# Hand-over of the K/V ring and score banks between images: ones columns moved to GpSimd, with a new semaphore for VectorE and TensorE

A Trainium2 kernel in raw Bass, reviewed for correctness before it was run.

## The reference

~~~python
import numpy as np
import jax
import jax.numpy as jnp
def _softmax(x, axis=-1):
    return jax.nn.softmax(x, axis=axis)
def _gelu(x):
    return jax.nn.gelu(x, approximate=True)
def _silu(x):
    return jax.nn.silu(x)
def _sigmoid(x):
    return jax.nn.sigmoid(x)
def _layernorm(x, axis=-1, eps=1e-5):
    m = jnp.mean(x, axis=axis, keepdims=True)
    v = jnp.var(x, axis=axis, keepdims=True)
    return (x - m) / jnp.sqrt(v + eps)
def _scatter_add(tgt, idx, src, axis=0):
    return tgt.at[idx].add(src)
def _segment_sum(src, seg, n):
    return jax.ops.segment_sum(src, seg, n)
kernel_name = 'mk_conv_preact_d1_conv_nchw256_46dfaa'
def setup_inputs(seed: int = 0):
    np.random.seed(seed)
    _w = jnp.asarray
    def _rec_inputs():
        import jax
        import jax.numpy as jnp
        _gk = jax.random.key(seed)
        x = -0.000125 + 0.9999 * jax.random.normal(jax.random.fold_in(_gk, 1), (8, 256, 128, 128), jnp.float32)
        return x
    x = _rec_inputs()
    def _L0_conv_setup():
        import jax, jax.numpy as jnp
        import numpy as np
        N_FEATS = 256
        N_HEAD = 8
        EPS_LN = 1e-05
        def sine_pos_embed(h, w, num_pos_feats, dtype=jnp.float32):
            eps = 1e-06
            scale = 2.0 * np.pi
            temperature = 10000.0
            y = (jnp.arange(1, h + 1, dtype=dtype) / (h + eps) * scale)[:, None, None]
            x = (jnp.arange(1, w + 1, dtype=dtype) / (w + eps) * scale)[None, :, None]
            dim_t = jnp.arange(num_pos_feats, dtype=dtype)
            dim_t = temperature ** (2.0 * jnp.floor(dim_t / 2.0) / num_pos_feats)
            def interleave(t):
                return jnp.stack((jnp.sin(t[..., 0::2]), jnp.cos(t[..., 1::2])), axis=-1).reshape(t.shape[:-1] + (num_pos_feats,))
            py = jnp.broadcast_to(interleave(y / dim_t), (h, w, num_pos_feats))
            px = jnp.broadcast_to(interleave(x / dim_t), (h, w, num_pos_feats))
            return jnp.concatenate((py, px), axis=-1)
        def _ln(t, g, b, eps=EPS_LN):
            mu = jnp.mean(t, axis=-1, keepdims=True)
            var = jnp.var(t, axis=-1, keepdims=True)
            return (t - mu) * jax.lax.rsqrt(var + eps) * g + b
        key = jax.random.key(seed)
        ks = jax.random.split(key, 4)
        b, c, h, w = (8, N_FEATS, 128, 128)
        d_k = c // N_HEAD
        s = 0.02
        return dict(x=jax.random.normal(ks[0], (b, c, h, w), jnp.float32), Wq=jax.random.normal(ks[1], (c, c), jnp.float32) * s, bq=jnp.zeros((c,), jnp.float32), Wk=jax.random.normal(ks[2], (c, c), jnp.float32) * s, bk=jnp.zeros((c,), jnp.float32), Wv=jax.random.normal(ks[3], (c, c), jnp.float32) * s, bv=jnp.zeros((c,), jnp.float32), gK=jnp.ones((N_HEAD, d_k), jnp.float32), bK=jnp.zeros((N_HEAD, d_k), jnp.float32), gV=jnp.ones((N_HEAD, d_k), jnp.float32), bV=jnp.zeros((N_HEAD, d_k), jnp.float32), g_ln=jnp.ones((c,), jnp.float32), b_ln=jnp.zeros((c,), jnp.float32))
    _L0_conv_all = _L0_conv_setup()
    _L0_conv_in = {k: v for k, v in _L0_conv_all.items() if k in ('Wq', 'bq', 'Wk', 'bk', 'Wv', 'bv', 'gK', 'bK', 'gV', 'bV', 'g_ln', 'b_ln', )}
    del _L0_conv_all
    return {
        "x": x,
        "L0_conv_Wq": _L0_conv_in["Wq"],
        "L0_conv_bq": _L0_conv_in["bq"],
        "L0_conv_Wk": _L0_conv_in["Wk"],
        "L0_conv_bk": _L0_conv_in["bk"],
        "L0_conv_Wv": _L0_conv_in["Wv"],
        "L0_conv_bv": _L0_conv_in["bv"],
        "L0_conv_gK": _L0_conv_in["gK"],
        "L0_conv_bK": _L0_conv_in["bK"],
        "L0_conv_gV": _L0_conv_in["gV"],
        "L0_conv_bV": _L0_conv_in["bV"],
        "L0_conv_g_ln": _L0_conv_in["g_ln"],
        "L0_conv_b_ln": _L0_conv_in["b_ln"],
    }
def reference(x, L0_conv_Wq, L0_conv_bq, L0_conv_Wk, L0_conv_bk, L0_conv_Wv, L0_conv_bv, L0_conv_gK, L0_conv_bK, L0_conv_gV, L0_conv_bV, L0_conv_g_ln, L0_conv_b_ln):
    import jax
    import jax.numpy as jnp
    def _L0_conv_ref(x, Wq, bq, Wk, bk, Wv, bv, gK, bK, gV, bV, g_ln, b_ln):
        import jax, jax.numpy as jnp
        import numpy as np
        N_FEATS = 256
        N_HEAD = 8
        EPS_LN = 1e-05
        def sine_pos_embed(h, w, num_pos_feats, dtype=jnp.float32):
            eps = 1e-06
            scale = 2.0 * np.pi
            temperature = 10000.0
            y = (jnp.arange(1, h + 1, dtype=dtype) / (h + eps) * scale)[:, None, None]
            x = (jnp.arange(1, w + 1, dtype=dtype) / (w + eps) * scale)[None, :, None]
            dim_t = jnp.arange(num_pos_feats, dtype=dtype)
            dim_t = temperature ** (2.0 * jnp.floor(dim_t / 2.0) / num_pos_feats)
            def interleave(t):
                return jnp.stack((jnp.sin(t[..., 0::2]), jnp.cos(t[..., 1::2])), axis=-1).reshape(t.shape[:-1] + (num_pos_feats,))
            py = jnp.broadcast_to(interleave(y / dim_t), (h, w, num_pos_feats))
            px = jnp.broadcast_to(interleave(x / dim_t), (h, w, num_pos_feats))
            return jnp.concatenate((py, px), axis=-1)
        def _ln(t, g, b, eps=EPS_LN):
            mu = jnp.mean(t, axis=-1, keepdims=True)
            var = jnp.var(t, axis=-1, keepdims=True)
            return (t - mu) * jax.lax.rsqrt(var + eps) * g + b
        b, c, h, w = x.shape
        d_k = c // N_HEAD
        n = h * w
        pos = sine_pos_embed(h, w, c // 2, dtype=x.dtype).reshape(1, n, c)
        xs = jnp.transpose(x, (0, 2, 3, 1)).reshape(b, n, c)
        qk_in = xs + pos
        def proj(t, W, bias):
            return (t @ W.T + bias).reshape(b, n, N_HEAD, d_k).transpose(0, 2, 1, 3)
        q = proj(qk_in, Wq, bq)
        k = proj(qk_in, Wk, bk)
        v = proj(xs, Wv, bv)
        k = _ln(k, gK[None, :, None, :], bK[None, :, None, :])
        v = _ln(v, gV[None, :, None, :], bV[None, :, None, :])
        scores = jnp.einsum('bhnd,bhne->bhde', k, v) / n
        out = jnp.einsum('bhnd,bhde->bhne', q, scores)
        out = out.transpose(0, 2, 1, 3).reshape(b, n, c)
        out = out + out
        out = _ln(out, g_ln, b_ln)
        return jnp.transpose(out.reshape(b, h, w, c), (0, 3, 1, 2))
    def _gn(v, G=32, eps=1e-5):
        B_, C_, H_, W_ = v.shape
        g = v.reshape(B_, G, C_ // G, H_, W_)
        m = jnp.mean(g, axis=(2, 3, 4), keepdims=True)
        s = jnp.var(g, axis=(2, 3, 4), keepdims=True)
        return ((g - m) / jnp.sqrt(s + eps)).reshape(v.shape)
    def _ln_c(v, eps=1e-6):
        m = jnp.mean(v, axis=1, keepdims=True)
        s = jnp.var(v, axis=1, keepdims=True)
        return (v - m) / jnp.sqrt(s + eps)
    def _ln_t(v, eps=1e-5):
        m = jnp.mean(v, axis=-1, keepdims=True)
        s = jnp.var(v, axis=-1, keepdims=True)
        return (v - m) / jnp.sqrt(s + eps)
    def _to_tokens(v):
        B_, C_, H_, W_ = v.shape
        return v.reshape(B_, C_, H_ * W_).transpose(0, 2, 1)
    def _from_tokens(t, like):
        B_, C_, H_, W_ = like.shape
        return t.transpose(0, 2, 1).reshape(B_, C_, H_, W_)
    x = x + _L0_conv_ref(_gn(x), L0_conv_Wq, L0_conv_bq, L0_conv_Wk, L0_conv_bk, L0_conv_Wv, L0_conv_bv, L0_conv_gK, L0_conv_bK, L0_conv_gV, L0_conv_bV, L0_conv_g_ln, L0_conv_b_ln)
    return x
_drawn_inputs = setup_inputs
def setup_inputs(seed=0):
    import zlib
    import numpy as np
    out = dict(_drawn_inputs(seed))
    spreads = {'L0_conv_bq': (0.0, 0.1),
     'L0_conv_bk': (0.0, 0.1),
     'L0_conv_bv': (0.0, 0.1),
     'L0_conv_gK': (1.0, 0.2),
     'L0_conv_bK': (0.0, 0.1),
     'L0_conv_gV': (1.0, 0.2),
     'L0_conv_bV': (0.0, 0.1),
     'L0_conv_g_ln': (1.0, 0.2),
     'L0_conv_b_ln': (0.0, 0.1)}
    factors = {}
    for name, (base, spread) in spreads.items():
        noise = np.random.default_rng([zlib.crc32(name.encode()), seed]).standard_normal(out[name].shape)
        drawn = base * np.exp(spread * noise) if base else spread * noise
        out[name] = jnp.asarray(drawn.astype(out[name].dtype))
    for name, factor in factors.items():
        out[name] = (out[name] * factor).astype(out[name].dtype)
    return out
~~~

## The kernel before

This version passed the check below.

Parts that the change does not touch are left out, as marked.

~~~python
from contextlib import ExitStack
import concourse.bass as bass
from concourse import mybir
ALU = mybir.AluOpType
ACT = mybir.ActivationFunctionType
F32 = mybir.dt.float32
F16 = mybir.dt.float16
AX = mybir.AxisListType
P = 128
B = 8
C = 256
CH = C // P
W = 128
ROWS = 128
NPIX = ROWS * W
HEADS = 8
DK = C // HEADS
HPC = HEADS // CH
GTILES = 4
GPIX = GTILES * W
GROUPS = ROWS // GTILES
PAIRS = 2 * GROUPS
UNIT = 2 * GPIX
UNITS = NPIX // UNIT
SPARE = 1
SLOTS = UNITS + SPARE
NUNITS = B * UNITS
HALF = ROWS // 2
EPS = 1e-5
KVR = 4
VROW = C + 1 + C + 1
WBOUND = 64.0
MBOUND = 32768.0
CONSTS = [("ident", P), ("lrot", P), ("lone", P), ("mask", P), ("blk8", P), ("pos", 2 * P), ("sel", HALF), ("ones", P)]
CAT = {}
# ... lines 36 to 39 left out
NCONST = _at
def sweep(eng, body, b):
    for g in (0, 1):
        body(b, g, g)
    with eng.Fori(0, (GROUPS - 4) // 2) as i:
        body(b, 2 * i + 2, 0)
        body(b, 2 * i + 3, 1)
    for g in (GROUPS - 2, GROUPS - 1):
        body(b, g, g % 2)
def ends(g):
    return (isinstance(g, int) and g == 0, isinstance(g, int) and g == GROUPS - 1)
def build(nc, x, Wq, bq, Wk, bk, Wv, bv, gK, bK, gV, bV, g_ln, b_ln, consts, y):
    with ExitStack() as ctx:
        def sb(name, shape, dt=F32):
            return ctx.enter_context(nc.sbuf_tensor(name, shape, dt))
        def sem(name):
            return ctx.enter_context(nc.semaphore(name))
# ... lines 57 to 75 left out
        lo = [sb(f"lo{i}", [P, CH, GPIX], F16) for i in range(2)]
        kv = [sb(f"kv{i}", [P, 2, VROW]) for i in range(KVR)]
        sq = [sb(f"sq{i}", [P, 2 * 2 * C]) for i in range(2)]
        kaug = [sb(f"kaug{i}", [P, 2, C]) for i in range(2)]
        ssum = sb("ssum", [P, 4, 2 * 2 * HEADS])
        std = sb("std", [P, 4, 2 * 2 * HEADS])
        rstd = sb("rstd", [P, 4, 2 * 2 * HEADS])
        stats = sb("stats", [P, CH, GROUPS, 6])
        obn = sb("obn", [P, 2, GTILES, 6])
        otmp = sb("otmp", [P, 2, 3, GTILES])
# ... lines 86 to 99 left out
        max_all = sb("max_all", [P, 8])
        zero16 = sb("zero16", [P, P + 1], F16)
        mmean = sb("mmean", [P, 4])
        z = [s[:].rearrange("p (t c) -> p t c", t=GTILES) for s in sq]
        wout = [t[:].rearrange("p a b -> p (a b)")[:, 0:CH * GPIX].rearrange("p (c t) -> p c t", c=CH) for t in kv[0:2]]
        flat = xr[:].rearrange("p s c t -> p (s c t)")
        def temp(i, n):
# ... lines 107 to 117 left out
        bq_rep = temp(10, CH * P).rearrange("p (j d) -> p j d", j=CH)
        m_cent = [u[0][:].rearrange("p c t -> p (c t)")[:, 0:3 * C].rearrange("p (m c) -> p m c", m=3)][0]
        s_gain = u[1][:].rearrange("p c t -> p (c t)")[:, 0:CH * P].rearrange("p (j d) -> p j d", j=CH)
        ps = ctx.enter_context(nc.psum_tensor("ps", [P, 8, 512], F32))
        kv_ps = [ps[:, 2 * i:2 * i + 2, :] for i in range(2)]
        o_ps = [ps[:, 2 * i:2 * i + 2, :].rearrange("p a (t c) -> p (a t) c", t=2) for i in range(2)]
        s_ps = [ps[:, 4 + j, 0:P + 1] for j in range(CH)]
        t_ps = [ps[:, 4 + 2 * i:6 + 2 * i, :] for i in range(2)]
        def const(name):
            a, b_ = CAT[name]
            return cst[:, a:b_]
        ident = const("ident")
        pos = const("pos").rearrange("p (c t) -> p c t", c=CH)
        params_loaded = sem("params_loaded")
        loaded = [sem(f"loaded{i}") for i in range(2)]
        stored = [sem(f"stored{i}") for i in range(2)]
        setup_dve = sem("setup_dve")
        setup_pe = sem("setup_pe")
        setup_pool = sem("setup_pool")
        max_ready = sem("max_ready")
        wc_ready = sem("wc_ready")
        lmat_ready = sem("lmat_ready")
        ring_free = sem("ring_free")
        stats_done = sem("stats_done")
        gn_dve = sem("gn_dve")
        gn_pe = sem("gn_pe")
        gn_act = sem("gn_act")
        u_ready = sem("u_ready")
        hi_ready = sem("hi_ready")
        lo_ready = sem("lo_ready")
        kv_proj = sem("kv_proj")
        kv_evac = sem("kv_evac")
        squared = sem("squared")
        summed = sem("summed")
        std_ready = sem("std_ready")
        rstd_ready = sem("rstd_ready")
        k_scaled = sem("k_scaled")
        scored = sem("scored")
        sums_done = sem("sums_done")
        mix_dve = sem("mix_dve")
        mix_pe = sem("mix_pe")
        o_ready = sem("o_ready")
        obn_ready = sem("obn_ready")
        ovar_step = sem("ovar_step")
        ovar_ready = sem("ovar_ready")
        ostd_ready = sem("ostd_ready")
        orstd_ready = sem("orstd_ready")
        z_ready = sem("z_ready")
        t_ready = sem("t_ready")
        w_ready = sem("w_ready")
        y_ready = sem("y_ready")
        x_dram = x.rearrange("b (c p) (k r) w -> b k p c (r w)", p=P, k=UNITS)
        y_dram = y.rearrange("b (c p) (k r) w -> b k p c (r w)", p=P, k=UNITS)
        def slot(n):
            return n % SLOTS
        def x_group(b, g, parity):
            s = slot(UNITS * b + (g - parity) // 2)
            t = slice(parity * GPIX, (parity + 1) * GPIX)
            if isinstance(s, int):
                return xr[:, s, :, t]
            return xr[:, bass.ds(s, 1), :, t].rearrange("p a c t -> p (a c) t")
        def wait_parts_free(eng, b, phase, g):
            if phase == 0:
                if not (isinstance(g, int) and g < 2):
                    eng.wait_ge(kv_proj, PAIRS * b + 2 * g - 2)
            elif isinstance(g, int) and g < 2:
                eng.wait_ge(kv_proj, PAIRS * b + PAIRS)
            else:
                eng.wait_ge(o_ready, GROUPS * b + g - 1)
        block = ctx.enter_context(nc.Block())
        @block.sync
        def _(sp):
            def load(n, par):
                if not isinstance(n, int) or n >= 2:
                    sp.wait_ge(loaded[par], (n - par) // 2 * 16)
                s = slot(n)
                if isinstance(n, int):
                    sp.dma_start(xr[:, s, :, :], x_dram[n // UNITS, n % UNITS]).then_inc(loaded[par], 16)
                else:
# ... lines 197 to 199 left out
            def store(m, par):
                sp.wait_ge(y_ready, 2 * m + 2)
                s = slot(m)
                if isinstance(m, int):
                    sp.dma_start(y_dram[m // UNITS, m % UNITS], xr[:, s, :, :]).then_inc(stored[par], 16)
                else:
# ... lines 206 to 208 left out
            def store_and_refill(m, par):
                store(m, par)
                sp.wait_ge(stored[1 - par], ((m - 1) // 2 + 1) * 16 if isinstance(m, int) else
                           ((m - 1 - (1 - par)) // 2) * 16 + 16)
                load(m - 1 + SLOTS, (par - 1 + SLOTS) % 2)
            sp.dma_start(cst[:], consts).then_inc(params_loaded, 16)
            for dst, src in ((wk_in, Wk), (wv_in, Wv), (wq_in, Wq)):
                sp.dma_start(dst, src.rearrange("(j p) c -> p j c", p=P)).then_inc(params_loaded, 16)
            for i, src in enumerate((bk, bv)):
                sp.dma_start(bias_in[:, i * C:(i + 1) * C], src.rearrange("(a c) -> a c", a=1).partition_broadcast(P)
                             ).then_inc(params_loaded, 16)
            for i, src in enumerate((gV, bV)):
                sp.dma_start(gv_in[:, i * C:(i + 1) * C],
                             src.rearrange("h d -> (h d)").rearrange("(a c) -> a c", a=1).partition_broadcast(P)
                             ).then_inc(params_loaded, 16)
            for i, src in enumerate((gK.rearrange("h d -> (h d)"), bK.rearrange("h d -> (h d)"), bq, g_ln, b_ln)):
                sp.dma_start(cols[:, i, :], src.rearrange("(j p) -> p j", p=P), allow_slow_non_contiguous=True
                             ).then_inc(params_loaded, 16)
            sp.wait_ge(ring_free, 1)
            for n in range(SLOTS):
                load(n, n % 2)
            store(0, 0)
            steps = NUNITS - SLOTS
            with sp.Fori(0, steps // 2) as i:
                store_and_refill(2 * i + 1, 1)
                store_and_refill(2 * i + 2, 0)
            for m in range(steps // 2 * 2 + 1, steps + 1):
                store_and_refill(m, m % 2)
            for m in range(steps + 1, NUNITS):
                store(m, m % 2)
            sp.wait_ge(stored[0], NUNITS // 2 * 16)
            sp.wait_ge(stored[1], NUNITS // 2 * 16)
        @block.vector
        def _(dve):
            step = [0]
            def link(ins):
                step[0] += 1
                ins.then_inc(setup_dve, 1)
                dve.wait_ge(setup_dve, step[0])
            dve.wait_ge(params_loaded, 16 * 13)
            dve.tensor_copy(sel[:], const("sel"))
            dve.tensor_copy(ones_hl[:], const("ones"))
            dve.memset(m_hi[:], 0.0)
            dve.memset(zero16[:], 0.0)
            for t in kaug:
                dve.memset(t[:], 1.0)
            for t in kv:
                dve.memset(t[:], 1.0)
            dve.memset(eps[:], EPS)
            dve.wait_ge(setup_pe, 1)
            link(dve.tensor_copy(wt, ps[:, 0:CH, :]))
            wt_h = wt.rearrange("p c (h d) -> p c h d", d=DK)
            hm = small[:, 0:32].rearrange("p (c h) -> p c h", c=CH)
            link(dve.tensor_reduce(hm, wt_h, AX.X, ALU.add))
            link(dve.tensor_scalar(small[:, 0:32], small[:, 0:32], -1.0 / DK, None, ALU.mult))
            for c in range(CH):
                ins = dve.tensor_tensor(wc[:, c, :].rearrange("p (h d) -> p h d", d=DK), wt_h[:, c],
                                        hm[:, c, :].unsqueeze(2).broadcast_to([P, 16, DK]), ALU.add)
            link(ins)
            bias_h = bias_in.rearrange("p (h d) -> p h d", d=DK)
            link(dve.tensor_reduce(small[:, 0:16], bias_h, AX.X, ALU.add))
            link(dve.tensor_scalar(small[:, 0:16], small[:, 0:16], -1.0 / DK, None, ALU.mult))
            link(dve.tensor_tensor(bias_c.rearrange("p (h d) -> p h d", d=DK), bias_h,
                                   small[:, 0:16].unsqueeze(2).broadcast_to([P, 16, DK]), ALU.add))
            link(dve.memset(small[:], 0.0))
            def absmax(col, src):
                return dve.tensor_reduce(small[:, col:col + 1], src, AX.XY, ALU.max, apply_absolute_value=True)
            absmax(0, wc)
            absmax(1, wq_in)
            for col, src in ((2, cols[:, 0:1, :]), (3, cols[:, 1:2, :]), (6, cols[:, 2:3, :])):
                absmax(col, src)
            absmax(4, gv_in[:, 0:C].rearrange("p (a c) -> p a c", a=1))
            link(absmax(5, gv_in[:, C:2 * C].rearrange("p (a c) -> p a c", a=1)))
            link(dve.tensor_tensor(small[:, 1:2], small[:, 1:2], small[:, 6:7], ALU.max))
            dve.tensor_copy(max_in[:], small[:, 0:8]).then_inc(max_ready, 1)
            dve.wait_ge(setup_pool, 1)
            link(dve.tensor_scalar(small[:, 8:16], max_all[:], 1e-12, None, ALU.max))
            link(dve.scalar_tensor_tensor(small[:, 16:17], small[:, 10:11], float(DK) ** 0.5, small[:, 11:12], ALU.mult, ALU.add))
            link(dve.scalar_tensor_tensor(small[:, 17:18], small[:, 12:13], float(DK) ** 0.5, small[:, 13:14], ALU.mult, ALU.add))
            link(dve.tensor_scalar(small[:, 16:18], small[:, 16:18], 1e-3, None, ALU.max))
            link(dve.tensor_tensor(small[:, 18:19], small[:, 16:17], small[:, 17:18], ALU.mult))
            link(dve.tensor_tensor(small[:, 19:20], small[:, 18:19], small[:, 9:10], ALU.mult))
            link(dve.reciprocal(small[:, 20:21], small[:, 8:9]))
            link(dve.reciprocal(small[:, 21:22], small[:, 19:20]))
            link(dve.tensor_scalar(small[:, 22:23], small[:, 20:21], WBOUND, None, ALU.mult))
            link(dve.tensor_scalar(small[:, 23:24], small[:, 21:22], MBOUND / (2 * DK), None, ALU.mult))
# ... lines 295 to 320 left out
            dve.wait_ge(setup_pe, 3)
            for j in range(CH):
                dve.tensor_scalar(wql[:, j, :], ps[:, 5 + j, 0:C], small[:, 24:25], None, ALU.mult)
                ins = dve.tensor_scalar(bql[:, j, :], ps[:, 5 + j, C:C + P], small[:, 24:25], None, ALU.mult)
            link(ins)
            dve.drain().then_inc(ring_free, 1)
            def unit_stats(b, k, par):
                n = UNITS * b + k
                dve.wait_ge(loaded[par], (n - par) // 2 * 16 + 16)
                for h in range(2):
                    xg = x_group(b, 2 * k + h, h)
                    for c in range(CH):
                        if isinstance(k, int):
                            dst = stats[:, c, 2 * k + h, :]
                        else:
                            dst = stats[:, c, bass.ds(2 * k + h, 1), :].rearrange("p a s -> p (a s)")
                        ins = dve.bn_stats(dst, xg[:, c, :])
                ins.then_inc(stats_done, 1)
            def group_norm(b):
                G = 8
                dve.wait_ge(stats_done, UNITS * b + UNITS)
                dve.memset(mmean[:, 3:4], 0.0)
                for c in range(CH):
                    ins = dve.bn_aggr(mv[:, c, :], stats[:, c].rearrange("p g s -> p (g s)"))
                ins.then_inc(gn_dve, 1)
                dve.wait_ge(gn_pe, 2 * b + 1)
                dve.tensor_copy(gmean[:], ps[:, 0, 0:CH]).then_inc(gn_dve, 1)
                dve.wait_ge(gn_dve, G * b + 2)
                dve.tensor_tensor(gdev[:], mv[:, :, 0], gmean[:], ALU.subtract).then_inc(gn_dve, 1)
                dve.wait_ge(gn_dve, G * b + 3)
                dve.tensor_tensor(gsq[:], gdev[:], gdev[:], ALU.mult).then_inc(gn_dve, 1)
                dve.wait_ge(gn_dve, G * b + 4)
                dve.tensor_tensor(gvar[:], gsq[:], mv[:, :, 1], ALU.add).then_inc(gn_dve, 1)
                dve.wait_ge(gn_act, b + 1)
                dve.reciprocal(grstd[:], gstd[:]).then_inc(gn_dve, 1)
                dve.wait_ge(gn_dve, G * b + 6)
            def group_shift(b):
                G = 8
                dve.scalar_tensor_tensor(gshift[:], gmean[:], -1.0, grstd[:], ALU.mult, ALU.mult).then_inc(gn_dve, 1)
                dve.wait_ge(y_ready, GROUPS * b)
                for t in kv[0:2]:
                    dve.memset(t[:].rearrange("p t (a c) -> p (t a) c", a=2)[:, 0:4, C:C + 1], 1.0)
                dve.wait_ge(gn_dve, G * b + 7)
                for c in range(CH):
                    ins = dve.tensor_scalar(posb[:, c, :], pos[:, c, :], gshift[:, c:c + 1], None, ALU.add)
                ins.then_inc(gn_dve, 1)
                dve.wait_ge(gn_dve, G * b + 8)
            def normalise(b, g, par):
                H = 2 * GROUPS * b + g
                if not (isinstance(g, int) and g < 2):
                    dve.wait_ge(hi_ready, H - 1)
                xg = x_group(b, g, par)
                for c in range(CH):
                    ins = dve.tensor_scalar(u[par][:, c, :], xg[:, c, :], gmean[:, c:c + 1], grstd[:, c:c + 1],
                                            ALU.subtract, ALU.mult)
                ins.then_inc(u_ready, 1)
            def low_part(b, g, par):
                H = 2 * GROUPS * b + g
                dve.wait_ge(hi_ready, H + 1)
                wait_parts_free(dve, b, 0, g)
                dve.tensor_tensor(lo[par][:], u[par][:], hi[par][:], ALU.subtract).then_inc(lo_ready, 1)
            def evacuate(b, p, q):
                Pn = PAIRS * b + p
                dve.wait_ge(kv_proj, Pn + 1)
                if not (isinstance(p, int) and p < KVR):
                    dve.wait_ge(scored, Pn - KVR + 1)
                for t in range(2):
                    src = kv_ps[q % 2][:, t, :].rearrange("p (a c) -> p a c", a=2)
                    dst = kv[q][:, t, :].rearrange("p (a c) -> p a c", a=2)[:, :, 0:C]
                    add = kv_add[:].rearrange("p (a c) -> p a c", a=2)
                    ins = dve.tensor_tensor(dst, src, add, ALU.add)
                ins.then_inc(kv_evac, 1)
            def sum_squares(b, p, q):
                Pn = PAIRS * b + p
                dve.wait_ge(squared, Pn + 1)
                dve.tensor_reduce(ssum[:, q, :], sq[q % 2][:].rearrange("p (h d) -> p h d", d=DK),
                                  AX.X, ALU.add).then_inc(summed, 1)
            def inverse_std(b, p, q):
                Pn = PAIRS * b + p
                dve.wait_ge(std_ready, Pn + 1)
                dve.reciprocal(rstd[:, q, :], std[:, q, :]).then_inc(rstd_ready, 1)
# ... lines 402 to 417 left out
            def mix(b):
                N = 6
                dve.wait_ge(sums_done, b + 1)
                for j in range(CH):
                    v0, one = (1, 0) if j == 0 else (0, P)
                    dve.tensor_tensor(s_gain[:, j, :], s_ps[j][:, v0:v0 + P], gvm[:, j, :], ALU.mult)
                    ins = dve.tensor_copy(mmean[:, j:j + 1], s_ps[j][:, one:one + 1])
                ins.then_inc(mix_dve, 1)
                dve.wait_ge(mix_dve, N * b + 1)
# ... lines 427 to 449 left out
            def with_positions(b, g, par):
                H = 2 * GROUPS * b + GROUPS + g
                if not (isinstance(g, int) and g < 2):
                    dve.wait_ge(lo_ready, H - 1)
                xg = x_group(b, g, par)
# ... lines 455 to 462 left out
            def out_stats(b, g, par):
                Gn = GROUPS * b + g
                dve.wait_ge(o_ready, Gn + 1)
                for t in range(GTILES):
# ... lines 467 to 476 left out
            def out_rstd(b, g, par):
                Gn = GROUPS * b + g
                dve.wait_ge(ostd_ready, Gn + 1)
                dve.reciprocal(orstd[:, par, :], ostd[:, par, :]).then_inc(orstd_ready, 1)
            def phase2_pair(b, it, more, first=False, last=False):
                for h in range(4):
                    g = 4 * it + h
                    if not (last and h == 3):
                        with_positions(b, g + 1, (h + 1) % 2)
                    out_stats(b, g, h % 2)
                    if more and not first and h % 2 == 0:
                        unit_stats(b + 1, 2 * it - 2 + h // 2, h // 2)
                    out_rstd(b, g, h % 2)
            def image(b, more):
# ... lines 491 to 499 left out
                with_positions(b, 0, 0)
                phase2_pair(b, 0, more, first=True)
                with dve.Fori(1, UNITS // 2 - 1) as it:
                    phase2_pair(b, it, more)
                phase2_pair(b, UNITS // 2 - 1, more, last=True)
                if more:
                    unit_stats(b + 1, UNITS - 2, 0)
# ... lines 507 to 510 left out
            with dve.Fori(0, B - 1) as b:
                image(b, True)
            image(B - 1, False)
        @block.scalar
        def _(act):
            def high_part(b, phase, g, par):
                H = 2 * GROUPS * b + GROUPS * phase + g
# ... lines 518 to 520 left out
            def square(b, p, q):
                Pn = PAIRS * b + p
                act.wait_ge(kv_evac, Pn + 1)
                if not (isinstance(p, int) and p < 2):
                    act.wait_ge(summed, Pn - 1)
                act.activation(sq[q % 2][:].rearrange("p (a c) -> p a c", c=C),
                               kv[q][:].rearrange("p t (a c) -> p (t a) c", a=2)[:, :, 0:C],
                               ACT.Square).then_inc(squared, 1)
            def kv_std(b, p, q):
# ... lines 530 to 542 left out
            def normalise_out(b, g, par):
                Gn = GROUPS * b + g
                act.wait_ge(ovar_ready, Gn + 1)
                act.activation(ostd[:, par, :], ovar[:, par, :], ACT.Sqrt, bias=eps[:, 2:3], scale=1.0 / C).then_inc(ostd_ready, 1)
                act.wait_ge(orstd_ready, Gn + 1)
                if not (isinstance(g, int) and g < 2):
                    act.wait_ge(t_ready, Gn - 1)
                for t in range(GTILES):
                    ins = act.activation(z[par][:, t, :], o_ps[par][:, t, :], ACT.Copy, scale=orstd[:, par, t:t + 1])
                ins.then_inc(z_ready, 1)
            def gain_bias(b, g, par):
                Gn = GROUPS * b + g
                act.wait_ge(t_ready, Gn + 1)
                if not (isinstance(g, int) and g < 2):
                    act.wait_ge(y_ready, Gn - 1)
                for c in range(CH):
                    ins = act.activation(wout[par][:, c, :], t_ps[par][:, c, :], ACT.Identity,
                                         bias=cols[:, 4, c:c + 1], scale=cols[:, 3, c:c + 1])
                ins.then_inc(w_ready, 1)
            def phase2_group(b, g, par):
                first, last = ends(g)
# ... lines 564 to 568 left out
            with act.Fori(0, B) as b:
                act.wait_ge(gn_pe, 2 * b + 2)
                act.activation(gstd[:], ps[:, 0, 2:2 + CH], ACT.Sqrt, bias=eps[:, 0:1]).then_inc(gn_act, 1)
                high_part(b, 0, 0, 0)
                sweep(act, phase1_group, b)
                kv_std(b, PAIRS - 1, 3)
                high_part(b, 1, 0, 0)
                sweep(act, phase2_group, b)
                gain_bias(b, GROUPS - 1, 1)
        @block.gpsimd
        def _(pool):
            pool.wait_ge(max_ready, 1)
            pool.partition_all_reduce(max_all[:], max_in[:], P, bass.bass_isa.ReduceOp.max).then_inc(setup_pool, 1)
            def scale_pair(b, p, q):
                Pn = PAIRS * b + p
                pool.wait_ge(rstd_ready, Pn + 1)
                if not (isinstance(p, int) and p < 2):
                    pool.wait_ge(scored, Pn - 1)
                r = rstd[:, q, :].rearrange("p (t a h) -> p t a h", t=2, a=2)
                pool.tensor_tensor(kaug[q % 2][:].rearrange("p t (h d) -> p t h d", d=DK)[:, :, :, 0:DK - 1],
                                   kv[q][:, :, 0:C].rearrange("p t (h d) -> p t h d", d=DK)[:, :, :, 0:DK - 1],
                                   r[:, :, 0, :].unsqueeze(3).broadcast_to([P, 2, HEADS, DK - 1]), ALU.mult
                                   ).then_inc(k_scaled, 1)
                v = kv[q][:, :, C + 1:2 * C + 1].rearrange("p t (h d) -> p t h d", d=DK)
                pool.tensor_tensor(v, v, r[:, :, 1, :].unsqueeze(3).broadcast_to([P, 2, HEADS, DK]), ALU.mult
                                   ).then_inc(k_scaled, 1)
            def low_part(b, g, par):
                H = 2 * GROUPS * b + GROUPS + g
                pool.wait_ge(hi_ready, H + 1)
                wait_parts_free(pool, b, 1, g)
                pool.tensor_tensor(lo[par][:], u[par][:], hi[par][:], ALU.subtract).then_inc(lo_ready, 1)
            def residual(b, g, par):
                Gn = GROUPS * b + g
                pool.wait_ge(w_ready, Gn + 1)
                xg = x_group(b, g, par)
                pool.tensor_tensor(xg, xg, wout[par], ALU.add).then_inc(y_ready, 1)
            def phase2_group(b, g, par):
                first, last = ends(g)
                if not last:
                    low_part(b, g + 1, 1 - par)
                if not first:
                    residual(b, g - 1, 1 - par)
            with pool.Fori(0, B) as b:
                for q in range(4):
                    scale_pair(b, q, q)
                with pool.Fori(1, PAIRS // 4) as i:
                    for q in range(4):
                        scale_pair(b, 4 * i + q, q)
                low_part(b, 0, 0)
                sweep(pool, phase2_group, b)
                residual(b, GROUPS - 1, 1)
        @block.tensor
        def _(pe):
            pe.wait_ge(params_loaded, 16 * 13)
            for c in range(CH):
                for i, w in enumerate((wk_in, wv_in)):
                    for j in range(CH):
                        mm = pe.transpose(ps[:, c, i * C + j * P:i * C + (j + 1) * P], w[:, j, c * P:(c + 1) * P], ident)
            mm.then_inc(setup_pe, 1)
            pe.wait_ge(wc_ready, 1)
            pe.matmul(ps[:, 2, 0:C], pos[:, 1, :], wc[:, 1, 0:C], start=True, stop=True)
            for h in range(2):
                for d in range(2):
                    mm = pe.matmul(ps[d * HALF:(d + 1) * HALF, 3 + h, 0:C], pos[:, 0, h * HALF:(h + 1) * HALF],
                                   wc[:, 0, 0:C], start=True, stop=True)
            mm.then_inc(setup_pe, 1)
            pe.wait_ge(lmat_ready, 1)
            for j in range(CH):
                pe.matmul(ps[:, 5 + j, 0:C], lmat[:, j, :], wq_in[:, j, :], start=True, stop=True)
                mm = pe.matmul(ps[:, 5 + j, C:C + P], lmat[:, j, :], bq_rep[:, j, :], start=True, stop=True)
            mm.then_inc(setup_pe, 1)
            def project(b, g, t, par, out):
                px = slice(t * W, (t + 1) * W)
                row = g * GTILES + t
                if isinstance(g, int):
                    s = sel[:, row % HALF:row % HALF + 1]
                    r = rowpart[:, row // HALF, :]
                else:
                    s = sel[:, bass.ds(row % HALF, 1)]
                    r = rowpart[:, bass.ds(row // HALF, 1), :].rearrange("p a c -> p (a c)")
                pe.matmul(out, hi[par][:, 0, px], wkv_hi[:, 0, :], start=True, stop=False)
                pe.matmul(out, hi[par][:, 0, px], wkv_lo[:, 0, :], start=False, stop=False)
                pe.matmul(out[:, 0:C], s.broadcast_to([P, P]), r, start=False, stop=False, skip_group_check=True)
                pe.matmul(out, lo[par][:, 0, px], wkv_hi[:, 0, :], start=False, stop=False)
                pe.matmul(out, hi[par][:, 1, px], wkv_hi[:, 1, :], start=False, stop=False)
                pe.matmul(out, hi[par][:, 1, px], wkv_lo[:, 1, :], start=False, stop=False)
                return pe.matmul(out, lo[par][:, 1, px], wkv_hi[:, 1, :], start=False, stop=True)
            def project_pair(b, g, h, par):
                Pn = PAIRS * b + 2 * g + h
                H = 2 * GROUPS * b + g
                if h == 0:
                    pe.wait_ge(lo_ready, H + 1)
                if not (isinstance(g, int) and g == 0):
                    pe.wait_ge(kv_evac, Pn - 1)
                for t in range(2):
                    mm = project(b, g, 2 * h + t, par, kv_ps[h][:, t, :])
                mm.then_inc(kv_proj, 1)
            def scores(b, p, q):
                Pn = PAIRS * b + p
                pe.wait_ge(k_scaled, 2 * Pn + 2)
                for t in range(2):
                    for j in range(CH):
                        v0 = C + j * (P + 1)
                        mm = pe.matmul(s_ps[j], kaug[q % 2][:, t, j * P:(j + 1) * P], kv[q][:, t, v0:v0 + P + 1],
                                       start=False, stop=False, skip_group_check=True)
                mm.then_inc(scored, 1)
            def phase1_group(b, g, par):
                q = 2 * par
                score = not (isinstance(g, int) and g < 2)
                if score:
                    scores(b, 2 * g - 4, q)
                project_pair(b, g, 0, par)
                if score:
                    scores(b, 2 * g - 3, q + 1)
                project_pair(b, g, 1, par)
            def project_out(b, g, par):
                H = 2 * GROUPS * b + GROUPS + g
                Gn = GROUPS * b + g
                pe.wait_ge(lo_ready, H + 1)
                if not (isinstance(g, int) and g < 2):
                    pe.wait_ge(z_ready, Gn - 1)
                for t in range(GTILES):
                    px = slice(t * W, (t + 1) * W)
                    out = o_ps[par][:, t, :]
                    first = True
                    for c in range(CH):
                        for st, m in ((hi, m_hi), (hi, m_lo), (lo, m_hi)):
                            pe.matmul(out, st[par][:, c, px], m[:, c, :], start=first, stop=False)
                            first = False
                    mm = pe.matmul(out, ones_hl[:], m_hi[:, 2, :], start=False, stop=True)
                mm.then_inc(o_ready, 1)
                return mm
            def transpose_back(b, g, par):
                Gn = GROUPS * b + g
                pe.wait_ge(z_ready, Gn + 1)
                if not (isinstance(g, int) and g < 2):
                    pe.wait_ge(w_ready, Gn - 1)
                for t in range(GTILES):
                    for c in range(CH):
                        mm = pe.transpose(t_ps[par][:, c, t * W:(t + 1) * W], z[par][:, t, c * P:(c + 1) * P], ident)
                mm.then_inc(t_ready, 1)
            def phase2_group(b, g, par):
                first, last = ends(g)
                project_out(b, g, par)
                if not first:
                    transpose_back(b, g - 1, 1 - par)
            with pe.Fori(0, B) as b:
                pe.wait_ge(gn_dve, 8 * b + 1)
                pe.matmul(ps[:, 0, 0:CH], const("blk8"), mv[:, :, 0], start=True, stop=True).then_inc(gn_pe, 1)
                pe.wait_ge(gn_dve, 8 * b + 5)
                pe.matmul(ps[:, 0, 2:2 + CH], const("blk8"), gvar[:], start=True, stop=True).then_inc(gn_pe, 1)
                pe.wait_ge(w_ready, GROUPS * b)
                for j in range(CH):
                    pe.matmul(s_ps[j], zero16[:, 0:P], zero16[:], start=True, stop=False, skip_group_check=True)
                sweep(pe, phase1_group, b)
                for p in range(PAIRS - 4, PAIRS):
                    scores(b, p, p % 4)
                for j in range(CH):
                    mm = pe.matmul(s_ps[j], zero16[:, 0:P], zero16[:], start=False, stop=True, skip_group_check=True)
                mm.then_inc(sums_done, 1)
                pe.wait_ge(mix_dve, 6 * b + 2)
                for m in range(3):
                    for j in range(CH):
                        st = wql[:, j, m * P:(m + 1) * P] if m < 2 else bql[:, j, :]
                        mm = pe.matmul(ps[:, m, j * P:(j + 1) * P], st, sprime[:, j, :], start=True, stop=True)
                mm.then_inc(mix_pe, 1)
                pe.wait_ge(mix_dve, 6 * b + 6)
                sweep(pe, phase2_group, b)
                transpose_back(b, GROUPS - 1, 1)
def _constants():
    import numpy as np
    f = np.float32
    out = np.zeros((P, NCONST), f)
    def put(name, a):
        out[:, CAT[name][0]:CAT[name][1]] = a
    put("ident", np.eye(P, dtype=f))
    same = np.kron(np.eye(P // DK, dtype=f), np.ones((DK, DK), f))
    put("mask", same)
    put("blk8", np.kron(np.eye(P // 8, dtype=f), np.full((8, 8), 0.125, f)))
    rot = np.eye(DK, dtype=f)
    rot[DK - 1, :] = -1
    rot[:, DK - 1] = 0
    one = np.zeros((DK, DK), f)
    one[:, DK - 1] = 1
    put("lrot", np.kron(np.eye(P // DK, dtype=f), rot))
    put("lone", np.kron(np.eye(P // DK, dtype=f), one))
    half = C // 2
    t = (np.arange(1, W + 1, dtype=f) / f(W + 1e-6) * f(2.0 * np.pi)).astype(f)
    dim = np.arange(half, dtype=f)
    dim = (f(10000.0) ** (f(2.0) * np.floor(dim / f(2.0)) / f(half))).astype(f)
    a = (t[None, :] / dim[:, None]).astype(f)
    feat = np.where(np.arange(half)[:, None] % 2 == 0, np.sin(a), np.cos(a)).astype(f)
    put("pos", np.concatenate([feat, feat], axis=1))
# ... lines 762 to 765 left out
_INS = ["x", "L0_conv_Wq", "L0_conv_bq", "L0_conv_Wk", "L0_conv_bk", "L0_conv_Wv", "L0_conv_bv", "L0_conv_gK",
        "L0_conv_bK", "L0_conv_gV", "L0_conv_bV", "L0_conv_g_ln", "L0_conv_b_ln"]
def kernel(**inputs):
# ... lines 769 to 771 left out
    from concourse.bass_utils import run_bass_kernel_spmd as _run
    nc = _bacc.Bacc("TRN2", target_bir_lowering=False, num_devices=1)
    arrays, args = {}, []
    for name in _INS:
        a = _np.ascontiguousarray(inputs[name])
        arrays[f"in_{name}_dram"] = a
        args.append(nc.dram_tensor(f"in_{name}_dram", a.shape, _mybir.dt.from_np(a.dtype), kind="ExternalInput").ap())
    arrays["consts_dram"] = _constants()
    args.append(nc.dram_tensor("consts_dram", (P, NCONST), _mybir.dt.float32, kind="ExternalInput").ap())
    args.append(nc.dram_tensor("out_0_dram", (B, C, ROWS, W), _mybir.dt.float32, kind="ExternalOutput").ap())
# ... lines 782 to 785 left out
~~~

## The change

The ones columns in `kv[0:2]`, which `wout` overwrites in phase 2, are now restored by GpSimd straight after its last `residual` of an image instead of by VectorE in `group_shift`. A new semaphore `kv_free`, raised once before the image loop and once per image, tells VectorE that the ring slots are free and TensorE that the transposes' banks are free. TensorE also clears the score accumulators after the projections of group 1 rather than before the sweep. The first projections of an image then need no separate wait on the previous image's tail, and two small memsets leave VectorE's queue.

~~~diff
--- before.py
+++ after.py
@@ -153,8 +153,9 @@
         rstd_ready = sem("rstd_ready")
         k_scaled = sem("k_scaled")
         scored = sem("scored")
         sums_done = sem("sums_done")
+        kv_free = sem("kv_free")
         mix_dve = sem("mix_dve")
         mix_pe = sem("mix_pe")
         o_ready = sem("o_ready")
         obn_ready = sem("obn_ready")
@@ -251,9 +252,9 @@
             dve.memset(m_hi[:], 0.0)
             dve.memset(zero16[:], 0.0)
             for t in kaug:
                 dve.memset(t[:], 1.0)
-            for t in kv:
+            for t in kv[2:]:
                 dve.memset(t[:], 1.0)
             dve.memset(eps[:], EPS)
             dve.wait_ge(setup_pe, 1)
             link(dve.tensor_copy(wt, ps[:, 0:CH, :]))
@@ -356,11 +357,9 @@
                 dve.wait_ge(gn_dve, G * b + 6)
             def group_shift(b):
                 G = 8
                 dve.scalar_tensor_tensor(gshift[:], gmean[:], -1.0, grstd[:], ALU.mult, ALU.mult).then_inc(gn_dve, 1)
-                dve.wait_ge(y_ready, GROUPS * b)
-                for t in kv[0:2]:
-                    dve.memset(t[:].rearrange("p t (a c) -> p (t a) c", a=2)[:, 0:4, C:C + 1], 1.0)
+                dve.wait_ge(kv_free, b + 1)
                 dve.wait_ge(gn_dve, G * b + 7)
                 for c in range(CH):
                     ins = dve.tensor_scalar(posb[:, c, :], pos[:, c, :], gshift[:, c:c + 1], None, ALU.add)
                 ins.then_inc(gn_dve, 1)
@@ -607,8 +606,13 @@
                 if not last:
                     low_part(b, g + 1, 1 - par)
                 if not first:
                     residual(b, g - 1, 1 - par)
+            def ones_beside_v():
+                for i in range(2):
+                    ins = pool.memset(kv[i][:].rearrange("p t (a c) -> p (t a) c", a=2)[:, :, C:C + 1], 1.0)
+                ins.then_inc(kv_free, 1)
+            ones_beside_v()
             with pool.Fori(0, B) as b:
                 for q in range(4):
                     scale_pair(b, q, q)
                 with pool.Fori(1, PAIRS // 4) as i:
@@ -616,8 +620,9 @@
                         scale_pair(b, 4 * i + q, q)
                 low_part(b, 0, 0)
                 sweep(pool, phase2_group, b)
                 residual(b, GROUPS - 1, 1)
+                ones_beside_v()
         @block.tensor
         def _(pe):
             pe.wait_ge(params_loaded, 16 * 13)
             for c in range(CH):
@@ -680,8 +685,12 @@
                 project_pair(b, g, 0, par)
                 if score:
                     scores(b, 2 * g - 3, q + 1)
                 project_pair(b, g, 1, par)
+                if isinstance(g, int) and g == 1:
+                    pe.wait_ge(kv_free, b + 1)
+                    for j in range(CH):
+                        pe.matmul(s_ps[j], zero16[:, 0:P], zero16[:], start=True, stop=False, skip_group_check=True)
             def project_out(b, g, par):
                 H = 2 * GROUPS * b + GROUPS + g
                 Gn = GROUPS * b + g
                 pe.wait_ge(lo_ready, H + 1)
@@ -716,11 +725,8 @@
                 pe.wait_ge(gn_dve, 8 * b + 1)
                 pe.matmul(ps[:, 0, 0:CH], const("blk8"), mv[:, :, 0], start=True, stop=True).then_inc(gn_pe, 1)
                 pe.wait_ge(gn_dve, 8 * b + 5)
                 pe.matmul(ps[:, 0, 2:2 + CH], const("blk8"), gvar[:], start=True, stop=True).then_inc(gn_pe, 1)
-                pe.wait_ge(w_ready, GROUPS * b)
-                for j in range(CH):
-                    pe.matmul(s_ps[j], zero16[:, 0:P], zero16[:], start=True, stop=False, skip_group_check=True)
                 sweep(pe, phase1_group, b)
                 for p in range(PAIRS - 4, PAIRS):
                     scores(b, p, p % 4)
                 for j in range(CH):
~~~

## The check

The check is the build for the chip, then a run in the instruction-level simulator with its race detector on. The run must end, and the outputs must be finite and agree with the reference within bounds. The ways it can end:

A. it passes
B. a data race: two accesses to the same memory (SBUF, PSUM or DRAM) that nothing orders, a PSUM bank conflict among them
C. a semaphore race: a wait that different increments can meet, or an increment or clear that is not ordered with a wait and can change what the wait sees
D. deadlock or hang: instructions wait on each other for ever, whether the build finds the cycle, the simulator stops, or the run times out
E. NaN or inf turns up in an output or on the way
F. wrong values: finite, but they differ from the reference by more than the check allows
G. a read of memory that was never written or still holds another tile's data, or an access out of bounds
H. the build refuses the kernel: no space, an operand or instruction that the hardware rules do not allow, or a check of the builder such as low-precision accumulation
I. the chip stops the program with an error

## The review, before the run

**Ring slots `kv[0]`, `kv[1]`.** In phase 2 they hold `wout`, flat elements 0 to 1023 of 1028. The ones columns lie at 256, 513, 770 and 1027, so the first three are destroyed each image.
- ACT writes `wout` in `gain_bias`, and GpSimd reads it in `residual` after `pool.wait_ge(w_ready, Gn + 1)`. `ones_beside_v()` follows `residual(b, GROUPS - 1, 1)` on the same queue, so ACT's writes to both slots are ordered before the memsets.
- VectorE's next writer is `evacuate`. `group_shift` now has `dve.wait_ge(kv_free, b + 1)` where `y_ready` stood. The increment comes after all residuals of image b-1, so it is at least as strong as the old wait. The old wait guarded these same slots, so `group_shift` must already precede the first `evacuate`.
- TensorE reads the ones columns in `scores`. It waits on `kv_free` at group 1 and on `k_scaled`, both of which come later than the memsets.
- ACT's next `gain_bias` overwrites the columns only after `t_ready`, which is downstream of `sums_done`. That is ordered.

**Uninitialised reads.** `for t in kv[2:]` stops filling the first two slots. `evacuate` writes 0:256 and 257:513 of each 514-element row, and the memset writes 256 and 513, so the row is complete. `square`, `scale_pair` and `scores` all read after these. Slots 2 and 3 are never aliased by `wout` and keep their setup ones.

**Score banks 4 and 5, shared with `t_ps`.** The clearing matmuls now follow `project_pair(b, 1, 1, par)`. `scores` first runs at g = 2, because `score` is false for the integers 0 and 1. `sweep` passes a true integer 1 exactly once per image, so the clear is emitted once, before every score.
- The last ACT reads of `t_ps` raise `w_ready` to GROUPS·b. GpSimd waits for it, then raises `kv_free`, and TensorE waits for that. The removed `w_ready` wait is implied.
- `project_pair` for groups 0 and 1 writes only banks 0 to 3. These held `o_ps`. TensorE's own last `transpose_back` waited for every `z_ready`, and `z_ready` follows `out_stats` through `orstd_ready`. The group-norm results in bank 0 are consumed before VectorE can raise `lo_ready`.

**Counts.** `kv_free` is 1 before the loop and b+2 after image b, ending at 9. Waits ask for b+1, at most 8. There is one incrementing engine and only `wait_ge`, so no ambiguity arises. The unawaited last increment has a precedent: the final `scored` value is never awaited either.

**Deadlock.** `kv_free` = b+1 needs image b-1's `residual`, `gain_bias` and `transpose_back`, none of which needs the parts of image b that wait for it. For b = 0 it needs `max_ready`, which VectorE raises in setup before any `kv_free` wait.

**Shapes.** `(t a)` merges because 514 = 2·257. `[:, :, C:C + 1]` equals the old `0:4` slice. An fp32 SBUF memset is legal on GpSimd.

**Numerics.** The same ones, zeros and matmuls are used, and the accumulation order is unchanged.

**Least trusted place.** It is `ones_beside_v` itself, in two respects.
- The memset of `kv[1]` overwrites bytes that the preceding GpSimd `residual` reads, with no wait on `y_ready` between them.
- Only the second memset increments, so `kv[0]` relies on in-order completion. The older GpSimd code signals every instruction.

The Trainium skill's "GPSIMD Engine Reference" page says consecutive Pool instructions do not synchronise the cores, but its hazard is reading partitions another core wrote. Here both instructions touch the same partitions, so each core meets its own read before its own write. Completion needs all eight cores, so the second memset finishing implies the first. Program order covers both, unless the detector demands a semaphore even for a write after a read on one engine.

The omitted setup lines could in principle use `kv[0:2]` as scratch, but the visible temporaries live in `xr` and `u`.

A 0.87, B 0.07, C 0.01, D 0.015, E 0.005, F 0.01, G 0.01, H 0.008, I 0.002

Forecast: A

## The result

The version failed with a data race.

~~~text
RaceCondition: Single-core race (core 0)
WRITE(kv0) without proper synchronization with prior op READ(kv0) which is Pool instruction #200, but this WRITE is only synchronized with Pool instructions through #199.
Prior Instruction I-2917 :  PL TensorTensor out=[dt.float32@x_ring_set:R[Pool_tmp_2926][[34816, 128], [1024, 2], [1, 512]]] in=[dt.float32@x_ring_set:R[Pool_tmp_2926][[34816, 128], [1024, 2], [1, 512]], dt.float32@kv0_set:[[1028, 128], [1, 1024]]] op=AluOpType.add  update:S[y_ready]++1
Current Instruction I-2938 :  PL Memset out=[dt.float32@kv0_set+256:[[1028, 128], [257, 4]]] mode=Const constant=1065353216 
~~~

## The repair

A later version passed the same check. Against the failing version:

~~~diff
--- before.py
+++ after.py
@@ -615,18 +615,19 @@
             with pool.Fori(0, B) as b:
                 for q in range(4):
                     scale_pair(b, q, q)
                 with pool.Fori(1, PAIRS // 4) as i:
                     for q in range(4):
                         scale_pair(b, 4 * i + q, q)
                 low_part(b, 0, 0)
                 sweep(pool, phase2_group, b)
                 residual(b, GROUPS - 1, 1)
+                pool.wait_ge(y_ready, GROUPS * b + GROUPS)
                 ones_beside_v()
         @block.tensor
         def _(pe):
             pe.wait_ge(params_loaded, 16 * 13)
             for c in range(CH):
                 for i, w in enumerate((wk_in, wv_in)):
                     for j in range(CH):
                         mm = pe.transpose(ps[:, c, i * C + j * P:i * C + (j + 1) * P], w[:, j, c * P:(c + 1) * P], ident)
             mm.then_inc(setup_pe, 1)
~~~

## Why

The fault is the last two lines of the GpSimd loop body. `residual(b, GROUPS - 1, 1)` is followed directly by `ones_beside_v()`, with no wait between them. The memsets overwrite bytes that GpSimd's own last two residual adds read, and no semaphore tells GpSimd that those two adds have completed.

**What overlaps.** `wout[0]` is the first 1024 elements of `kv0`, and the message prints that read as `[1, 1024]`. The memset starts at 256 with step 257 and count 4, so it writes elements 256, 513, 770 and 1027. The first three lie inside the read. The update `S[y_ready]++1` identifies the reader as a `residual`.

**Which residual.** `wout[par]` with `par` 0 belongs to even groups. GROUPS is 32, so the last add that reads `kv0` is `residual(b, 30, 0)`, issued by `phase2_group` at g = 31. After it come `residual(b, 31, 1)`, which reads `kv1`, and then the memset of `kv0`.

**What GpSimd knows by then.** The last wait on its queue is `pool.wait_ge(w_ready, Gn + 1)` for group 31.
- ACT raises that count in `gain_bias(b, 31, 1)`, after `act.wait_ge(y_ready, Gn - 1)`.
- In image 0 that wait asks for 30, which means the adds of groups 0 to 29 have completed.
- The adds of groups 30 and 31 are not covered.

The adds of groups 29 and 30 are adjacent on GpSimd, because the last group issues no `low_part`. This matches the message: GpSimd is known through #199, and the conflicting read is #200.

The printed GpSimd instructions put this add at 194: 1 reduce, 2 memsets, 128 scalings, 32 low parts and 31 adds. What makes up the other six is not shown. A whole image adds 194 instructions, so #200 falls in image 0.

The set-up call of `ones_beside_v()` is not the reported one, because no residual precedes it. The memset of `kv1` after `residual(b, 31, 1)` has the same gap. The run stopped before reporting it.

**The repair.** One line removes the race: `pool.wait_ge(y_ready, GROUPS * b + GROUPS)` before `ones_beside_v()`. Each image raises `y_ready` 32 times, and only in `residual`. The wait is therefore met exactly when all 32 adds of image b have completed. That covers `kv0` (group 30) and `kv1` (group 31) together.

All the adds it waits for stand earlier on the same queue, and their own waits do not depend on the memsets of that image. No cycle arises. The line adds a real ordering between the reads and the writes and turns off no check.

**What is unrelated.** These parts stand unchanged in the version that passed:
- the shorter set-up loop `for t in kv[2:]`;
- the `kv_free` waits in VectorE and TensorE;
- the clearing of `s_ps` moved behind group 1;
- the single increment on the second memset only.

The runs do not show whether a wait for the add of group 30 alone would have moved the report to `kv1`. The code says it would. Not run.

## On a chip

Probably only the checker objects. The Trainium skill's "GPSIMD Engine Reference" has each core start the next instruction once it has finished its share of the last, with core k on its own 16 partitions; add and memset cover the same 128 partitions, so each core would read before it overwrites. That page's measured hazard is a read of partitions another core wrote; this write after a read was not run on a chip.

## The review in hindsight

The review found the place and then forecast A. Under its least trusted place it wrote that the memset "overwrites bytes that the preceding GpSimd `residual` reads, with no wait on `y_ready` between them", which is the fault. The step that went wrong is "Program order covers both, unless the detector demands a semaphore even for a write after a read on one engine." Program order was taken as enough for the first of the two points, and the condition in that sentence was left open. The second point, the single increment, stands in the version that passed.

Calling `kv_free` "at least as strong as the old wait" rests on program order too, but it concerns VectorE, and the run, which stopped first, does not test it. It says nothing of the memsets: the old ones followed `dve.wait_ge(y_ready, GROUPS * b)`, which waited for all the adds' own completions, while the new ones follow waits that leave two adds open.

Following the semaphores would have shown the gap. The wait on `w_ready` for group 31 leads back to `act.wait_ge(y_ready, Gn - 1)`, which guarantees adds 0 to 29 and leaves 30 and 31 open. The review also named the overlap with a GpSimd read only for `kv[1]`. The report came on `kv[0]`, whose memset runs first and conflicts with the add of group 30.

The printed code also waits on its own engine elsewhere. In VectorE's setup, `link` waits between the last reader of `small` and `link(dve.memset(small[:], 0.0))`, a write after a read on one engine.

The analysis of counts, shapes, score banks and deadlock agrees with the repaired version passing.

## What to carry to other kernels

When a buffer's refill moves to the engine that reads the buffer last, the old cross-engine wait disappears, but the race detector still wants the read's completion before the write. Follow the waits on that engine's queue back to numbers and see which of its own instructions they prove complete; here they stopped two adds short. Here a wait on `y_ready`, the reader's own completion semaphore, at the full count, closed the gap.
